# A change to a kernel

A Trainium2 kernel in Tile for eight cores. Each change is traced through the code before it is run; then its result is given, and at the end why.

## The inputs

From the reference program:

~~~python
kernel_name = 'mk_conv_preact_d2_conv_nchw64_r2_4a0ae2'
~~~

The reference program's inputs, by name, type and shape, before any split over the cores:

~~~text
x: bfloat16 [16, 32, 112, 112]
L1_conv_gn1_w: bfloat16 [32]
L1_conv_gn1_b: bfloat16 [32]
L1_conv_conv1_w: bfloat16 [32, 33, 3, 3]
L1_conv_conv1_b: bfloat16 [32]
L1_conv_gn2_w: bfloat16 [32]
L1_conv_gn2_b: bfloat16 [32]
L1_conv_conv2_w: bfloat16 [32, 33, 3, 3]
L1_conv_conv2_b: bfloat16 [32]
L1_conv_gn3_w: bfloat16 [32]
L1_conv_gn3_b: bfloat16 [32]
~~~

## The kernel

This version passes the check below.

~~~python
import numpy as np
import ml_dtypes
from concourse import mybir
import concourse.bass as bass
from concourse.replica_groups import get_dma_mask_from_physical
from concourse.libnrt import logical_to_physical_core_id, PhysicalAddress
F32 = mybir.dt.float32
BF = mybir.dt.bfloat16
ALU = mybir.AluOpType
AF = mybir.ActivationFunctionType
EPS = 1e-5
STEPS = 6
DT = 1.0 / STEPS
ACT_BANKS = (0, 1, 2)
DVE_BANKS = (3, 4, 5, 6)
NPIX = 112 * 112
EB = 8
def input_shard_spec():
    return {"x": (("core_a", "core_b", "hbm"), None, None, None)}
def _consts():
    n = 112
    k = np.arange(n)[:, None].astype(np.float64)
    m = np.arange(n)[None, :].astype(np.float64)
    d = np.cos(np.pi * (2.0 * m + 1.0) * k / (2.0 * n))
    s = np.full((n, 1), np.sqrt(2.0 / n))
    s[0, 0] = np.sqrt(1.0 / n)
    dct_t = (s * d).T
    ch = np.arange(128) % 32
    same = (ch[:, None] == ch[None, :]).astype(np.float32)
    g = np.concatenate([0.25 * same, same / (n * n), 0.25 * same * len(DVE_BANKS) / 7], axis=1).astype(np.float32)
    rep = (np.arange(32)[:, None] == ch[None, :]).astype(np.float32)
    sel = np.zeros((9, 3, 128), np.float32)
    for v in range(3):
        for t in (0, 1, 2):
            sel[3 * t, v, 0] = 1.0
            sel[3 * t + 2, v, 1] = 1.0
        if v == 1:
            sel[0:3, v, 2] = 1.0
            sel[0, v, 3] = -1.0
            sel[2, v, 4] = -1.0
        if v == 2:
            sel[6:9, v, 5] = 1.0
            sel[6, v, 6] = -1.0
            sel[8, v, 7] = -1.0
    ind = np.zeros((8, 6, 120), np.float32)
    for st in range(6):
        t = -st / STEPS
        ind[0, st, 0:8:2] = t
        ind[1, st, 1:8:2] = t
        e = ind[:, st, 8:]
        e[2, :] = t
        e[5, :] = t
        for r in (0, 3, 6):
            e[r, 0] = t
        for r in (1, 4, 7):
            e[r, 111] = t
    bf = ml_dtypes.bfloat16
    return dct_t.astype(bf), g, same.astype(bf), rep.astype(bf), sel.reshape(9, 384).astype(bf), ind.reshape(8, 720).astype(bf)
def kernel(tc, ins, outs):
    nc = tc.nc
    x, out = ins["x"], outs[0]
    PE, V, S, G = nc.tensor, nc.vector, nc.scalar, nc.gpsimd
    c_dct, c_g, c_same, c_rep, c_sel, c_ind = _consts()
    land = nc.dram_tensor("land", [16, 32, 112, 112], BF)
    with tc.sbuf_pool(name="sb", bufs=1) as sb, \
            tc.sbuf_pool(name="sm", bufs=4) as sm, \
            tc.psum_pool(name="psa", bufs=3) as psa, \
            tc.psum_pool(name="psb", bufs=3) as psb, \
            tc.psum_pool(name="pqa", bufs=1) as pqa, \
            tc.psum_pool(name="pqb", bufs=1) as pqb:
        ps, pq = (psa, psb), (pqa, pqb)
        d_dct = nc.inline_tensor(c_dct, name="c_dct")
        d_g = nc.inline_tensor(c_g, name="c_g")
        d_same = nc.inline_tensor(c_same, name="c_same")
        d_rep = nc.inline_tensor(c_rep, name="c_rep")
        d_sel = nc.inline_tensor(c_sel, name="c_sel")
        d_ind = nc.inline_tensor(c_ind, name="c_ind")
        dct = sb.tile([112, 112], BF, name="dct")
        gm = sb.tile([128, 384], F32, name="gm")
        same = sb.tile([128, 128], BF, name="same")
        rep = sb.tile([32, 128], BF, name="rep")
        sel = sb.tile([9, 3, 128], BF, name="sel")
        ind = sb.tile([128, 6, 120], BF, name="ind")
        wraw = [sb.tile([32, 33, 9], BF, name="wraw%d" % i) for i in range(2)]
        par = sb.tile([32, 6], BF, name="par")
        xh = [sb.tile([112, 32, 112], BF, name="xh%d" % i) for i in range(2)]
        xc = [sb.tile([128, 28, 112], BF, name="xc%d" % i) for i in range(2)]
        epst = sb.tile([128, 1], F32, name="epst")
        V.memset(epst[:], EPS)
        zero = sb.tile([128, 1], F32, name="zero")
        V.memset(zero[:], 0.0)
        warm = sb.tile([128, 1], F32, name="warm")
        S.activation(warm[:], epst[:], AF.Sqrt, bias=zero[:])
        G.memset(ind[:], 0.0)
        def load_x(i):
            nc.sync.dma_start(out=xh[i][:], in_=x[i].rearrange("c h w -> h c w"))
            for p in range(4):
                nc.sync.dma_start(out=xc[i][32 * p:32 * p + 32],
                                  in_=x[i].rearrange("c (i p) w -> p c i w", p=4)[p])
        nc.sync.dma_start(out=dct[:], in_=d_dct[:, :])
        load_x(0)
        nc.sync.dma_start(out=gm[:], in_=d_g[:, :])
        nc.sync.dma_start(out=same[:], in_=d_same[:, :])
        nc.sync.dma_start(out=rep[:], in_=d_rep[:, :])
        for j in range(2):
            nc.sync.dma_start(out=wraw[j][:].rearrange("o i t -> o (i t)"),
                              in_=ins["L1_conv_conv%d_w" % (j + 1)][:, :, :, :].rearrange("o i a b -> o (i a b)"))
        for j in range(3):
            nc.gpsimd.dma_start(out=par[:, 2 * j:2 * j + 1],
                                in_=ins["L1_conv_gn%d_w" % (j + 1)][:].rearrange("(c o) -> c o", o=1))
            nc.gpsimd.dma_start(out=par[:, 2 * j + 1:2 * j + 2],
                                in_=ins["L1_conv_gn%d_b" % (j + 1)][:].rearrange("(c o) -> c o", o=1))
        load_x(1)
        nc.sync.dma_start(out=sel[:].rearrange("a b c -> a (b c)"), in_=d_sel[:, :])
        nc.sync.dma_start(out=ind[0:8].rearrange("a b c -> a (b c)"), in_=d_ind[:, :])
        wb, wcor = [], []
        pp = sb.tile([128, 6], F32, name="pp")
        aw = sb.tile([128, 2], F32, name="aw")
        nbw = sb.tile([128, 2], F32, name="nbw")
        sg = sb.tile([128, 2], F32, name="sg")
        up = sb.tile([128, 4], F32, name="up")
        bk = sb.tile([128, 6, 2], F32, name="bk")
        def prep_weights():
            pv = pq[0].tile([128, 512], F32, name="pq")
            PE.matmul(pv[:, 0:6], lhsT=rep[:], rhs=par[:], start=True, stop=True)
            V.tensor_copy(pp[:], pv[:, 0:6])
            V.tensor_scalar(sg[:], pp[:, 0:4:2], 0.0, 2.0, op0=ALU.is_ge, op1=ALU.mult)
            V.tensor_scalar(sg[:], sg[:], -1.0, None, op0=ALU.add)
            V.tensor_tensor(aw[:], pp[:, 0:4:2], sg[:], op=ALU.mult)
            V.tensor_scalar(aw[:], aw[:], 1e-18, None, op0=ALU.max)
            V.reciprocal(nbw[:], aw[:])
            V.scalar_tensor_tensor(nbw[:], in0=nbw[:], scalar=-1.0, in1=pp[:, 1:4:2], op0=ALU.mult, op1=ALU.mult)
            V.tensor_scalar(up[:, 0:2], pp[:, 4:6], DT, None, op0=ALU.mult)
            V.tensor_scalar(up[:, 2:4], up[:, 0:2], sg[:, 0:1], None, op0=ALU.mult)
            V.memset(bk[:, 0], 0.0)
            for k in range(1, 6):
                V.tensor_scalar(bk[:, k, 0:1], up[:, 3:4], float(k), None, op0=ALU.mult)
                V.tensor_scalar(bk[:, k, 1:2], up[:, 3:4], 2.0 * k, None, op0=ALU.mult)
            idn = sb.tile([32, 32], BF, name="idn")
            V.tensor_scalar(idn[:], rep[:, 0:32], sg[0:32, 1:2], None, op0=ALU.mult)
            for j in range(2):
                ident = idn[:] if j == 0 else rep[:, 0:32]
                wp = sb.tile([32, 3, 5, 32], BF, name="wp%d" % j)
                G.memset(wp[:], 0.0)
                for dx in range(3):
                    G.tensor_copy(wp[:, dx, 1:4], wraw[j][:, 1:33, dx:9:3].rearrange("o i k -> o k i"))
                pw = pq[0].tile([128, 512], F32, name="pq")
                for dx in range(3):
                    for jj in range(2):
                        PE.matmul(pw[:, (dx * 2 + jj) * 32:(dx * 2 + jj) * 32 + 32],
                                  lhsT=wp[:, dx, 1 - jj:5 - jj, :], rhs=ident, start=True, stop=True)
                w = sb.tile([128, 3 + j, 3, 64], BF, name="wb%d" % j)
                wv = w[:].rearrange("p v a b -> p v (a b)")
                V.tensor_copy(wv[:, 0], pw[:, 0:192])
                V.tensor_copy(wv[0:64, 1], pw[64:128, 0:192])
                V.tensor_copy(wv[64:128, 1], pw[0:64, 0:192])
                if j == 0:
                    V.tensor_copy(wv[:, 2], wv[:, 1])
                    V.memset(w[0:32, 2, :, 0:32], 0.0)
                    V.memset(w[96:128, 2, :, 32:64], 0.0)
                else:
                    V.tensor_copy(wv[:, 2], wv[:, 0])
                    V.memset(w[0:32, 2, :, 0:32], 0.0)
                    V.tensor_copy(wv[:, 3], wv[:, 1])
                    V.memset(w[32:64, 3, :, 32:64], 0.0)
                wb.append(w)
                pt0 = pq[0].tile([128, 512], F32, name="pq")
                PE.matmul(pt0[0:9, 0:32], lhsT=wraw[j][:, 0, :], rhs=ident, start=True, stop=True)
                w0t = sb.tile([9, 32], BF, name="w0t%d" % j)
                V.tensor_copy(w0t[:], pt0[0:9, 0:32])
                pc = pq[0].tile([128, 512], F32, name="pq")
                for v in range(3):
                    PE.matmul(pc[:, 32 * v:32 * v + 32], lhsT=sel[:, v, :], rhs=w0t[:], start=True, stop=True)
                cs = []
                combos = ((0, 0), (2, 1)) if j == 0 else ((0, 0), (1, 0), (0, 2))
                for ci, (a, b) in enumerate(combos):
                    cw = sb.tile([128, 64], BF, name="cw%d%d" % (j, ci))
                    V.tensor_copy(cw[:, 0:32], pc[:, 32 * a:32 * a + 32])
                    V.tensor_copy(cw[:, 32:64], pc[:, 32 * b:32 * b + 32])
                    cs.append(cw)
                wcor.append(cs)
        def flat(ap):
            return ap.rearrange("p a b -> p (a b)")
        def stat_tail(im, tag, st, sa=None, px=None):
            tag += "ab"[im]
            pt = pq[im].tile([128, 512], F32, name="pq") if px is None else px
            pm = pt[:, 448:450]
            opened = px is not None
            def acc(col, n, lhs, rhs, stop):
                nonlocal opened
                for h in (0, 64):
                    PE.matmul(pm[h:h + 64, col:col + n], lhsT=lhs[:, h:h + 64], rhs=rhs, start=not opened, stop=stop,
                              skip_group_check=True)
                opened = True
            if sa is not None:
                n = len(ACT_BANKS)
                acc(0, 2, gm[:, 128:256], sa[:, n - 1:n + 1], False)
                for k in range(n - 1):
                    acc(0, 1, gm[:, 128:256], sa[:, k:k + 1], False)
            with tc.high_priority():
                mv = sm.tile([128, 2], F32, name="mv" + tag)
                V.bn_aggr(mv[:], st[:].rearrange("p a b -> p (a b)"))
                V.scalar_tensor_tensor(mv[:, 1:2], in0=mv[:, 0:1], scalar=mv[:, 0:1], in1=mv[:, 1:2],
                                       op0=ALU.mult, op1=ALU.add)
                acc(0, 2, gm[:, 0:128] if sa is None else gm[:, 256:384], mv[:], True)
                var = sm.tile([128, 4], F32, name="va" + tag)
                V.tensor_copy(var[:, 3:4], pm[:, 0:1])
                m = var[:, 3:4]
                V.scalar_tensor_tensor(var[:, 0:1], in0=m, scalar=m, in1=pm[:, 1:2],
                                       op0=ALU.mult, op1=ALU.subtract, reverse1=True)
                S.activation(var[:, 1:2], var[:, 0:1], AF.Sqrt, bias=epst[:, 0:1])
                V.reciprocal(var[:, 2:3], var[:, 1:2])
            return m, var
        def threshold(im, tag, sd, k, m):
            tau = sm.tile([128, 2], F32, name="tau" + tag + "ab"[im])
            V.scalar_tensor_tensor(tau[:, 0:1], in0=sd, scalar=nbw[:, k:k + 1], in1=m, op0=ALU.mult, op1=ALU.add)
            return tau
        def scale_weights(im, j, r):
            V.tensor_scalar(ws[im][j][:].rearrange("p v a b -> p (v a b)"), wb[j][:].rearrange("p v a b -> p (v a b)"),
                            r, aw[:, j:j + 1], op0=ALU.mult, op1=ALU.mult)
        yb = [sb.tile([128, 28, 112], BF, name="y%d" % i) for i in range(2)]
        x1b = [sb.tile([128, 28, 112], BF, name="x1%d" % i) for i in range(2)]
        hx = [sb.tile([128, 28, 112], BF, name="hx%d" % i) for i in range(2)]
        pb = [sb.tile([128, 28, 112], BF, name="pb%d" % i) for i in range(2)]
        tb = [sb.tile([128, 28, 112], BF, name="tb%d" % i) for i in range(2)]
        Sn = [[sb.tile([128, 28, 116], BF, name="s%d%d" % (i, k)) for k in range(2)] for i in range(2)]
        Tn = [[sb.tile([128, 28, 116], BF, name="t%d%d" % (i, k)) for k in range(2)] for i in range(2)]
        ws = [[sb.tile([128, 3 + j, 3, 64], BF, name="ws%d%d" % (i, j)) for j in range(2)] for i in range(2)]
        for i in range(2):
            for k in range(2):
                G.memset(Sn[i][k][:, :, 0:2], 0.0)
                G.memset(Sn[i][k][:, :, 114:116], 0.0)
        def norm(src, tau, dst, b0, b1, eng):
            d = dst[:, b0:b1, 2:114]
            if eng == "act":
                S.activation(d, src[:, b0:b1], AF.Relu, bias=tau[:, 1:2])
                return
            V.tensor_scalar(d, src[:, b0:b1], tau[:, 0:1], tau[:, 0:1], op0=ALU.max, op1=ALU.subtract)
        def dma(o, i):
            nc.sync.dma_start(out=o, in_=i)
        def early_y(im):
            s, t = Sn[im][0], Tn[im][0]
            G.tensor_copy(t[64:128, 0:1], s[64:128, 27:28])
            for b0, b1 in ((0, 4), (4, EB)):
                G.tensor_copy(t[0:64, b0:b1], s[0:64, b0:b1])
                a = max(b0, 1)
                G.tensor_copy(t[64:128, a:b1], s[64:128, a - 1:b1 - 1])
        def early_h(im):
            s, t = Sn[im][1], Tn[im][1]
            for b0, b1 in ((0, 4), (4, EB)):
                G.tensor_copy(t[64:128, b0:b1], s[64:128, b0:b1])
                G.tensor_copy(t[0:64, b0:b1], s[0:64, b0 + 1:b1 + 1])
        def late_y(im, b0, b1):
            s, t = Sn[im][0], Tn[im][0]
            dma(t[0:64, b0:b1], s[0:64, b0:b1])
            dma(t[64:128, b0:b1], s[64:128, b0 - 1:b1 - 1])
        def late_h(im, b0, b1):
            s, t = Sn[im][1], Tn[im][1]
            dma(t[64:128, b0:b1], s[64:128, b0:b1])
            e = min(b1, 27)
            dma(t[0:64, b0:e], s[0:64, b0 + 1:e + 1])
            if b1 == 28:
                dma(t[0:64, 27:28], s[0:64, 0:1])
        def conv(im, ci, step, st, sa, px=None):
            s, t = Sn[im][ci], Tn[im][ci]
            w = ws[im][ci]
            src = ((t, 1), (s, 0)) if ci == 0 else ((s, 0), (t, 1))
            corr = step > 0
            iN = ind[:, step, 0:8].rearrange("p (a b) -> p a b", b=2)
            iE = ind[:, step, 8:120]
            h = hx[im]
            for b in range(7):
                pt = ps[im].tile([128, 4, 112], F32, name="pt")
                ops = [[], []]
                for hf in range(2):
                    o = pt[64 * hf:64 * hf + 64]
                    seam = None
                    if hf == 0 and b == 0:
                        seam, wv, cv = 0, 2, wcor[ci][1]
                    elif ci == 1 and hf == 1 and b == 6:
                        seam, wv, cv = 3, 3, wcor[ci][2]
                    tl, wn = src[hf]
                    if seam is None:
                        r0, r1 = 0, 4
                    else:
                        r0, r1 = (1, 4) if seam == 0 else (0, 3)
                        for dx in range(3):
                            ops[hf].append((o[:, seam], w[:, wv, dx], tl[:, 4 * b + seam, dx + 1:dx + 113]))
                        if corr:
                            ops[hf].append((o[:, seam], cv[:], iE))
                    for dx in range(3):
                        ops[hf].append((o[:, r0:r1], w[:, wn, dx], tl[:, 4 * b + r0:4 * b + r1, dx + 1:dx + 113]))
                    if corr:
                        ops[hf].append((o[:, r0:r1, 0:112:111], wcor[ci][0][:], iN[:, r0:r1]))
                for q in range(max(len(ops[0]), len(ops[1]))):
                    for hf in range(2):
                        if q < len(ops[hf]):
                            oo, l, r = ops[hf][q]
                            PE.matmul(oo, lhsT=l, rhs=r, start=q == 0, stop=q == len(ops[hf]) - 1,
                                      skip_group_check=True)
                hb = h[:, 4 * b:4 * b + 4]
                if b in ACT_BANKS:
                    k = ACT_BANKS.index(b)
                    S.activation(hb, pt[:], AF.Copy, accum_out=sa[:, k:k + 1])
                    if b == ACT_BANKS[-1]:
                        S.activation(tb[im][:, 0:4 * b + 4], h[:, 0:4 * b + 4], AF.Square,
                                     accum_out=sa[:, k + 1:k + 2])
                else:
                    S.activation(hb, pt[:], AF.Copy)
                    V.bn_stats(st[:, b - DVE_BANKS[0]], flat(hb))
                if px is not None:
                    pr = pb[im][:, 4 * b:4 * b + 4]
                    G.tensor_tensor(pr, yb[im][:, 4 * b:4 * b + 4], hb, op=ALU.mult)
                    for h0 in (0, 64):
                        PE.matmul(px[h0:h0 + 64, 0:448], lhsT=same[:, h0:h0 + 64], rhs=flat(pr), start=b == 0, stop=b == 6,
                                  skip_group_check=True)
        def image(im):
            X = "ab"[im]
            st = sm.tile([128, 7, 6], F32, name="st" + X)
            for b in range(7):
                V.bn_stats(st[:, b], flat(xc[im][:, 4 * b:4 * b + 4]))
            o1 = sb.tile([112, 112, 32], BF, name="o1" + X)
            for g in range(8):
                pt = ps[im].tile([128, 4, 112], F32, name="pt")
                for c in range(4):
                    PE.matmul(pt[0:112, c], lhsT=xh[im][:, 4 * g + c, :], rhs=dct[:],
                              start=True, stop=True, skip_group_check=True)
                S.activation(o1[:, :, 4 * g:4 * g + 4].rearrange("p k c -> p c k"), pt[0:112], AF.Copy)
            m, vs = stat_tail(im, "x", st)
            yield "dct1"
            x1 = x1b[im]
            st = sm.tile([128, 7, 6], F32, name="st" + X)
            for b in range(7):
                pt = ps[im].tile([128, 4, 112], F32, name="pt")
                for k in range(4):
                    i = 4 * b + k
                    PE.matmul(pt[:, k], lhsT=o1[:, 4 * i:4 * i + 4, :], rhs=dct[:],
                              start=True, stop=True, skip_group_check=True)
                if b == 0:
                    V.memset(pt[0:32, 0, 0:1], 0.0)
                xb = flat(x1[:, 4 * b:4 * b + 4])
                V.scalar_tensor_tensor(xb, in0=flat(pt[:]), scalar=vs[:, 2:3],
                                       in1=flat(xc[im][:, 4 * b:4 * b + 4]), op0=ALU.mult, op1=ALU.add)
                V.bn_stats(st[:, b], xb)
            yield "dct2"
            m, vs = stat_tail(im, "y", st)
            v0 = sm.tile([128, 4], F32, name="v0" + X)
            V.tensor_tensor(v0[:, 0:1], vs[:, 2:3], sg[:, 0:1], op=ALU.mult)
            V.scalar_tensor_tensor(v0[:, 1:2], in0=m, scalar=-1.0, in1=v0[:, 0:1], op0=ALU.mult, op1=ALU.mult)
            y = yb[im]
            for b0, b1 in ((14, 28), (0, 14)):
                V.tensor_scalar(y[:, b0:b1], x1[:, b0:b1], v0[:, 0:1], v0[:, 1:2], op0=ALU.mult, op1=ALU.add)
            V.scalar_tensor_tensor(v0[:, 2:3], in0=vs[:, 0:1], scalar=vs[:, 2:3], in1=vs[:, 2:3],
                                   op0=ALU.mult, op1=ALU.mult)
            sd = sm.tile([128, 2], F32, name="sd" + X)
            S.activation(sd[:, 0:1], v0[:, 2:3], AF.Sqrt, bias=epst[:, 0:1])
            m = zero[:]
            vy = v0[:, 2:3]
            yield "y0"
            for step in range(STEPS):
                last = step == STEPS - 1
                with tc.high_priority():
                    V.reciprocal(sd[:, 1:2], sd[:, 0:1])
                    tau = threshold(im, "u", sd[:, 0:1], 0, m)
                    scale_weights(im, 0, sd[:, 1:2])
                    norm(y, tau, Sn[im][0], 27, 28, "dve")
                    norm(y, tau, Sn[im][0], 0, EB, "dve")
                    early_y(im)
                    for b0, b1 in ((EB, 16), (16, 27)):
                        norm(y, tau, Sn[im][0], b0, b1, "dve")
                        late_y(im, b0, b1 if b1 < 27 else 28)
                if last:
                    V.tensor_scalar(tb[im][:], y[:], sg[:, 0:1], None, op0=ALU.mult)
                    G.tensor_tensor(y[:], tb[im][:], x1[:], op=ALU.add)
                yield "norm1"
                st = sm.tile([128, len(DVE_BANKS), 6], F32, name="sv" + X)
                sa = sm.tile([128, 8], F32, name="sa" + X)
                conv(im, 0, step, st, sa)
                yield "conv1"
                m, vs = stat_tail(im, "c", st, sa)
                with tc.high_priority():
                    tau = threshold(im, "c", vs[:, 1:2], 1, m)
                    norm(hx[im], tau, Sn[im][1], 0, EB + 1, "dve")
                    scale_weights(im, 1, vs[:, 2:3])
                    early_h(im)
                    norm(hx[im], tau, Sn[im][1], EB + 1, 17, "dve")
                    late_h(im, EB, 16)
                    norm(hx[im], tau, Sn[im][1], 17, 28, "dve")
                    late_h(im, 16, 28)
                yield "norm2"
                st = sm.tile([128, len(DVE_BANKS), 6], F32, name="sv" + X)
                sa = sm.tile([128, 8], F32, name="sa" + X)
                px = None if last else pq[im].tile([128, 512], F32, name="pq")
                conv(im, 1, step, st, sa, px)
                yield "conv2"
                m, vs = stat_tail(im, "d", st, sa, px)
                u = 0 if last else 2
                sc = sm.tile([128, 2], F32, name="sc" + X)
                V.tensor_tensor(sc[:, 0:1], vs[:, 2:3], up[:, u:u + 1], op=ALU.mult)
                V.scalar_tensor_tensor(sc[:, 1:2], in0=m, scalar=sc[:, 0:1], in1=up[:, u + 1:u + 2],
                                       op0=ALU.mult, op1=ALU.subtract, reverse1=True)
                if not last:
                    sx = sm.tile([128, 4], F32, name="sx" + X)
                    S.activation(flat(pb[im][:, 0:4]), px[:, 0:448], AF.Copy, scale=2.0 / NPIX, accum_out=sx[:, 0:1])
                    V.scalar_tensor_tensor(sx[:, 1:2], in0=m, scalar=bk[:, step, 1:2], in1=sx[:, 0:1],
                                           op0=ALU.mult, op1=ALU.subtract, reverse1=True)
                    V.scalar_tensor_tensor(sx[:, 2:3], in0=vs[:, 0:1], scalar=sc[:, 0:1], in1=sx[:, 1:2],
                                           op0=ALU.mult, op1=ALU.add)
                    V.scalar_tensor_tensor(sx[:, 3:4], in0=sx[:, 2:3], scalar=sc[:, 0:1], in1=vy,
                                           op0=ALU.mult, op1=ALU.add)
                    vy = sx[:, 3:4]
                    sd = sm.tile([128, 2], F32, name="sd" + X)
                    S.activation(sd[:, 0:1], vy, AF.Sqrt, bias=epst[:, 0:1])
                t = tb[im]
                for ck, (b0, b1) in enumerate(((14, 28), (0, 14))):
                    V.tensor_scalar(t[:, b0:b1], hx[im][:, b0:b1], sc[:, 0:1], sc[:, 1:2], op0=ALU.mult, op1=ALU.add)
                    V.tensor_tensor(y[:, b0:b1], y[:, b0:b1], t[:, b0:b1], op=ALU.add)
                m = bk[:, step + 1, 0:1] if not last else None
                yield "end"
        prep_weights()
        a, b = image(0), image(1)
        for _ in range(5):
            next(a)
        pend = [b, a]
        while pend:
            for g in list(pend):
                if next(g, None) is None:
                    pend.remove(g)
        with tc.collective(replica_groups=[list(range(8))], shared_outs=[land[:]], sems=8) as cc:
            for arm in tc.SwitchCoreId([mybir.EngineType.Pool, mybir.EngineType.SP]):
                rank = arm.logical % 8
                tgt = logical_to_physical_core_id(arm.logical - rank, arm.node_id_4)
                pa = PhysicalAddress.from_phys(tgt, node_id=arm.node_id_4)
                if rank == 0:
                    cc.wait_entry_barrier(synchronizes=[land[:]])
                    for s in range(2):
                        for p in range(4):
                            nc.sync.dma_start(out=out[s].rearrange("c (i p) w -> p c i w", p=4)[p],
                                              in_=yb[s][32 * p:32 * p + 32])
                    for r in range(1, 8):
                        src = logical_to_physical_core_id(arm.logical + r, arm.node_id_4)
                        n = bin(get_dma_mask_from_physical(src, tgt)).count("1")
                        cc.wait_inc(cc.sems[r], 2 * n, acquire=[land[2 * r:2 * r + 2]])
                        nc.sync.dma_start(out=out[2 * r:2 * r + 2].rearrange("b c h w -> (b c) (h w)"),
                                          in_=land[2 * r:2 * r + 2].rearrange("b c h w -> (b c) (h w)"))
                else:
                    m = get_dma_mask_from_physical(int(arm) % 128, tgt)
                    bits = [i for i in range(16) if m >> i & 1]
                    n = len(bits) // 4
                    for s in range(2):
                        cc.remote_dma_fused([bass.RemoteDMATransfer(
                            dma_engine_mask=sum(1 << q for q in bits[n * p:n * p + n]),
                            srcs=[yb[s][32 * p:32 * p + 32].rearrange("c i w -> c (i w)")],
                            dsts=[bass.Dst(land[2 * rank + s].rearrange("c (i p) w -> p c i w", p=4)[p],
                                           rid=pa.rid, pnc=pa.pnc, write_sem=cc.sems[rank].sem)],
                            alu_op=bass.HOSTGEN_ALU_COPY) for p in range(4)])
~~~

## The check

Each version is built for the chip and then run in the instruction-level simulator with its race detector on. The run must end, and the outputs must be finite and agree with the reference within bounds. A version can fail by a data race, a semaphore race, a deadlock, NaN or inf, wrong values, a read of memory that it has not written, or a refusal by the build. The simulator fills memory that was never written with NaN and refuses most reads of bytes that still belong to an earlier tile. Tile gives a tile its slot at its first write; tiles of one tag take their slots in the order in which the code first writes them, while other ready work may be reordered; a deadlock over slots is found when the kernel is built.

## Change 1, to the kernel above

~~~diff
--- before.py
+++ after.py
@@ -11,8 +11,10 @@
 EPS = 1e-5
 STEPS = 6
 DT = 1.0 / STEPS
-ACT_BANKS = (0, 1, 2)
-DVE_BANKS = (3, 4, 5, 6)
+ORDER = ((1, 2, 3, 4, 5, 6, 0), (0, 1, 2, 3, 4, 5, 6))
+N_ACT = 3
+N_DVE = 7 - N_ACT
+DVE_PROD = (2, 4)
 NPIX = 112 * 112
 EB = 8
 def input_shard_spec():
@@ -27,7 +29,7 @@
     dct_t = (s * d).T
     ch = np.arange(128) % 32
     same = (ch[:, None] == ch[None, :]).astype(np.float32)
-    g = np.concatenate([0.25 * same, same / (n * n), 0.25 * same * len(DVE_BANKS) / 7], axis=1).astype(np.float32)
+    g = np.concatenate([0.25 * same, same / (n * n), 0.25 * same * N_DVE / 7], axis=1).astype(np.float32)
     rep = (np.arange(32)[:, None] == ch[None, :]).astype(np.float32)
     sel = np.zeros((9, 3, 128), np.float32)
     for v in range(3):
@@ -193,7 +195,7 @@
                               skip_group_check=True)
                 opened = True
             if sa is not None:
-                n = len(ACT_BANKS)
+                n = N_ACT
                 acc(0, 2, gm[:, 128:256], sa[:, n - 1:n + 1], False)
                 for k in range(n - 1):
                     acc(0, 1, gm[:, 128:256], sa[:, k:k + 1], False)
@@ -212,12 +214,14 @@
                 V.reciprocal(var[:, 2:3], var[:, 1:2])
             return m, var
         def threshold(im, tag, sd, k, m):
-            tau = sm.tile([128, 2], F32, name="tau" + tag + "ab"[im])
+            tau = sm.tile([128, 1], F32, name="tau" + tag + "ab"[im])
             V.scalar_tensor_tensor(tau[:, 0:1], in0=sd, scalar=nbw[:, k:k + 1], in1=m, op0=ALU.mult, op1=ALU.add)
             return tau
         def scale_weights(im, j, r):
-            V.tensor_scalar(ws[im][j][:].rearrange("p v a b -> p (v a b)"), wb[j][:].rearrange("p v a b -> p (v a b)"),
-                            r, aw[:, j:j + 1], op0=ALU.mult, op1=ALU.mult)
+            q = sm.tile([128, 1], F32, name="q%d" % j + "ab"[im])
+            V.tensor_tensor(q[:], r, aw[:, j:j + 1], op=ALU.mult)
+            S.activation(ws[im][j][:].rearrange("p v a b -> p (v a b)"), wb[j][:].rearrange("p v a b -> p (v a b)"),
+                         AF.Copy, scale=q[:, 0:1])
         yb = [sb.tile([128, 28, 112], BF, name="y%d" % i) for i in range(2)]
         x1b = [sb.tile([128, 28, 112], BF, name="x1%d" % i) for i in range(2)]
         hx = [sb.tile([128, 28, 112], BF, name="hx%d" % i) for i in range(2)]
@@ -228,39 +232,30 @@
         ws = [[sb.tile([128, 3 + j, 3, 64], BF, name="ws%d%d" % (i, j)) for j in range(2)] for i in range(2)]
         for i in range(2):
             for k in range(2):
-                G.memset(Sn[i][k][:, :, 0:2], 0.0)
-                G.memset(Sn[i][k][:, :, 114:116], 0.0)
-        def norm(src, tau, dst, b0, b1, eng):
-            d = dst[:, b0:b1, 2:114]
-            if eng == "act":
-                S.activation(d, src[:, b0:b1], AF.Relu, bias=tau[:, 1:2])
-                return
-            V.tensor_scalar(d, src[:, b0:b1], tau[:, 0:1], tau[:, 0:1], op0=ALU.max, op1=ALU.subtract)
+                for t in (Sn[i][k], Tn[i][k]):
+                    G.memset(t[:, :, 0:2], 0.0)
+                    G.memset(t[:, :, 114:116], 0.0)
+        def norm(src, tau, dst, s0, d0, n, lo=0, hi=128):
+            V.tensor_scalar(dst[lo:hi, d0:d0 + n, 2:114], src[lo:hi, s0:s0 + n], tau[lo:hi, 0:1], tau[lo:hi, 0:1],
+                            op0=ALU.max, op1=ALU.subtract)
         def dma(o, i):
             nc.sync.dma_start(out=o, in_=i)
-        def early_y(im):
-            s, t = Sn[im][0], Tn[im][0]
-            G.tensor_copy(t[64:128, 0:1], s[64:128, 27:28])
-            for b0, b1 in ((0, 4), (4, EB)):
-                G.tensor_copy(t[0:64, b0:b1], s[0:64, b0:b1])
+        def pool(o, i):
+            G.tensor_copy(o, i)
+        def shift(im, ci, b0, b1, cp):
+            s, t = Sn[im][ci], Tn[im][ci]
+            if ci == 0:
+                cp(t[0:64, b0:b1], s[0:64, b0:b1])
                 a = max(b0, 1)
-                G.tensor_copy(t[64:128, a:b1], s[64:128, a - 1:b1 - 1])
-        def early_h(im):
-            s, t = Sn[im][1], Tn[im][1]
-            for b0, b1 in ((0, 4), (4, EB)):
-                G.tensor_copy(t[64:128, b0:b1], s[64:128, b0:b1])
-                G.tensor_copy(t[0:64, b0:b1], s[0:64, b0 + 1:b1 + 1])
-        def late_y(im, b0, b1):
-            s, t = Sn[im][0], Tn[im][0]
-            dma(t[0:64, b0:b1], s[0:64, b0:b1])
-            dma(t[64:128, b0:b1], s[64:128, b0 - 1:b1 - 1])
-        def late_h(im, b0, b1):
-            s, t = Sn[im][1], Tn[im][1]
-            dma(t[64:128, b0:b1], s[64:128, b0:b1])
-            e = min(b1, 27)
-            dma(t[0:64, b0:e], s[0:64, b0 + 1:e + 1])
-            if b1 == 28:
-                dma(t[0:64, 27:28], s[0:64, 0:1])
+                cp(t[64:128, a:b1], s[64:128, a - 1:b1 - 1])
+                if b0 == 0:
+                    cp(t[64:128, 0:1], s[64:128, 27:28])
+            else:
+                cp(t[64:128, b0:b1], s[64:128, b0:b1])
+                e = min(b1, 27)
+                cp(t[0:64, b0:e], s[0:64, b0 + 1:e + 1])
+                if b1 == 28:
+                    cp(t[0:64, 27:28], s[0:64, 0:1])
         def conv(im, ci, step, st, sa, px=None):
             s, t = Sn[im][ci], Tn[im][ci]
             w = ws[im][ci]
@@ -269,7 +264,7 @@
             iN = ind[:, step, 0:8].rearrange("p (a b) -> p a b", b=2)
             iE = ind[:, step, 8:120]
             h = hx[im]
-            for b in range(7):
+            for n, b in enumerate(ORDER[ci]):
                 pt = ps[im].tile([128, 4, 112], F32, name="pt")
                 ops = [[], []]
                 for hf in range(2):
@@ -299,21 +294,26 @@
                             PE.matmul(oo, lhsT=l, rhs=r, start=q == 0, stop=q == len(ops[hf]) - 1,
                                       skip_group_check=True)
                 hb = h[:, 4 * b:4 * b + 4]
-                if b in ACT_BANKS:
-                    k = ACT_BANKS.index(b)
-                    S.activation(hb, pt[:], AF.Copy, accum_out=sa[:, k:k + 1])
-                    if b == ACT_BANKS[-1]:
-                        S.activation(tb[im][:, 0:4 * b + 4], h[:, 0:4 * b + 4], AF.Square,
-                                     accum_out=sa[:, k + 1:k + 2])
+                if n < N_ACT:
+                    S.activation(hb, pt[:], AF.Copy, accum_out=sa[:, n:n + 1])
+                    if n == N_ACT - 1:
+                        b0 = 4 * ORDER[ci][0]
+                        S.activation(pb[im][:, b0:b0 + 4 * N_ACT], h[:, b0:b0 + 4 * N_ACT], AF.Square,
+                                     accum_out=sa[:, n + 1:n + 2])
+                elif n == 6:
+                    V.bn_stats(st[:, n - N_ACT], flat(pt[:]))
+                    S.activation(hb, pt[:], AF.Copy)
                 else:
                     S.activation(hb, pt[:], AF.Copy)
-                    V.bn_stats(st[:, b - DVE_BANKS[0]], flat(hb))
+                    V.bn_stats(st[:, n - N_ACT], flat(hb))
                 if px is not None:
-                    pr = pb[im][:, 4 * b:4 * b + 4]
-                    G.tensor_tensor(pr, yb[im][:, 4 * b:4 * b + 4], hb, op=ALU.mult)
+                    e = V if b in DVE_PROD else G
+                    e.tensor_tensor(tb[im][:, 4 * b:4 * b + 4], yb[im][:, 4 * b:4 * b + 4], hb, op=ALU.mult)
+            if px is not None:
+                for b in range(7):
                     for h0 in (0, 64):
-                        PE.matmul(px[h0:h0 + 64, 0:448], lhsT=same[:, h0:h0 + 64], rhs=flat(pr), start=b == 0, stop=b == 6,
-                                  skip_group_check=True)
+                        PE.matmul(px[h0:h0 + 64, 0:448], lhsT=same[:, h0:h0 + 64], rhs=flat(tb[im][:, 4 * b:4 * b + 4]),
+                                  start=b == 0, stop=b == 6, skip_group_check=True)
         def image(im):
             X = "ab"[im]
             st = sm.tile([128, 7, 6], F32, name="st" + X)
@@ -359,36 +359,48 @@
             yield "y0"
             for step in range(STEPS):
                 last = step == STEPS - 1
+                SN, TN = Sn[im][0], Tn[im][0]
                 with tc.high_priority():
+                    tau = threshold(im, "u", sd[:, 0:1], 0, m)
                     V.reciprocal(sd[:, 1:2], sd[:, 0:1])
-                    tau = threshold(im, "u", sd[:, 0:1], 0, m)
                     scale_weights(im, 0, sd[:, 1:2])
-                    norm(y, tau, Sn[im][0], 27, 28, "dve")
-                    norm(y, tau, Sn[im][0], 0, EB, "dve")
-                    early_y(im)
-                    for b0, b1 in ((EB, 16), (16, 27)):
-                        norm(y, tau, Sn[im][0], b0, b1, "dve")
-                        late_y(im, b0, b1 if b1 < 27 else 28)
+                    norm(y, tau, SN, 3, 3, 5)
+                    norm(y, tau, TN, 4, 4, 4, 0, 64)
+                    norm(y, tau, TN, 3, 4, 4, 64, 128)
+                    if step == 0:
+                        upd = lambda b0, b1: None
+                    upd(10, 19)
+                    norm(y, tau, SN, 8, 8, 11)
+                    shift(im, 0, 8, 12, pool)
+                    shift(im, 0, 12, 19, dma)
+                    upd(19, 28)
+                    norm(y, tau, SN, 19, 19, 9)
+                    shift(im, 0, 19, 28, dma)
+                    norm(y, tau, SN, 0, 0, 3)
+                    shift(im, 0, 0, 4, dma)
                 if last:
                     V.tensor_scalar(tb[im][:], y[:], sg[:, 0:1], None, op0=ALU.mult)
                     G.tensor_tensor(y[:], tb[im][:], x1[:], op=ALU.add)
                 yield "norm1"
-                st = sm.tile([128, len(DVE_BANKS), 6], F32, name="sv" + X)
+                st = sm.tile([128, N_DVE, 6], F32, name="sv" + X)
                 sa = sm.tile([128, 8], F32, name="sa" + X)
                 conv(im, 0, step, st, sa)
                 yield "conv1"
                 m, vs = stat_tail(im, "c", st, sa)
+                SN, TN, h = Sn[im][1], Tn[im][1], hx[im]
                 with tc.high_priority():
+                    scale_weights(im, 1, vs[:, 2:3])
                     tau = threshold(im, "c", vs[:, 1:2], 1, m)
-                    norm(hx[im], tau, Sn[im][1], 0, EB + 1, "dve")
-                    scale_weights(im, 1, vs[:, 2:3])
-                    early_h(im)
-                    norm(hx[im], tau, Sn[im][1], EB + 1, 17, "dve")
-                    late_h(im, EB, 16)
-                    norm(hx[im], tau, Sn[im][1], 17, 28, "dve")
-                    late_h(im, 16, 28)
+                    norm(h, tau, SN, 0, 0, 5)
+                    norm(h, tau, TN, 1, 0, 4, 0, 64)
+                    norm(h, tau, TN, 0, 0, 4, 64, 128)
+                    norm(h, tau, SN, 5, 5, 8)
+                    shift(im, 1, 4, 8, pool)
+                    norm(h, tau, SN, 13, 13, 15)
+                    shift(im, 1, 8, 16, dma)
+                    shift(im, 1, 16, 28, dma)
                 yield "norm2"
-                st = sm.tile([128, len(DVE_BANKS), 6], F32, name="sv" + X)
+                st = sm.tile([128, N_DVE, 6], F32, name="sv" + X)
                 sa = sm.tile([128, 8], F32, name="sa" + X)
                 px = None if last else pq[im].tile([128, 512], F32, name="pq")
                 conv(im, 1, step, st, sa, px)
@@ -411,10 +423,15 @@
                     vy = sx[:, 3:4]
                     sd = sm.tile([128, 2], F32, name="sd" + X)
                     S.activation(sd[:, 0:1], vy, AF.Sqrt, bias=epst[:, 0:1])
-                t = tb[im]
-                for ck, (b0, b1) in enumerate(((14, 28), (0, 14))):
-                    V.tensor_scalar(t[:, b0:b1], hx[im][:, b0:b1], sc[:, 0:1], sc[:, 1:2], op0=ALU.mult, op1=ALU.add)
-                    V.tensor_tensor(y[:, b0:b1], y[:, b0:b1], t[:, b0:b1], op=ALU.add)
+                def upd(b0, b1, sc=sc):
+                    t = hx[im][:, b0:b1]
+                    V.tensor_scalar(t, hx[im][:, b0:b1], sc[:, 0:1], sc[:, 1:2], op0=ALU.mult, op1=ALU.add)
+                    V.tensor_tensor(y[:, b0:b1], y[:, b0:b1], t, op=ALU.add)
+                with tc.high_priority():
+                    upd(0, 10)
+                    if last:
+                        upd(10, 19)
+                        upd(19, 28)
                 m = bk[:, step + 1, 0:1] if not last else None
                 yield "end"
         prep_weights()
~~~

### Trace

1. Hunks in order.
 - Constants: `ORDER`, `N_ACT = 3`, `N_DVE = 4` and `DVE_PROD` replace the bank tuples. `gm`'s third block uses `N_DVE`.
 - `stat_tail`: `n = N_ACT`.
 - `threshold`: tau becomes [128,1].
 - `scale_weights`: new sm tags q0a, q1a, q0b, q1b; the weight scaling moves to ScalarE.
 - Pads of `Tn` are now memset as well as those of `Sn`.
 - `norm` takes a source row, a destination row, a count and a partition range. `shift` replaces early/late copies.
 - `conv`: bank order, Square scratch in `pb`, products in `tb`, `bn_stats` from PSUM for n = 6, px matmuls moved after the bank loop.
 - `image`: T rows partly written by VectorE; the y update is split and deferred through `upd`.

2. Statistics bookkeeping. For ci = 0 the order is 1,2,3,4,5,6,0. Trips n = 0,1,2 write sa columns 0,1,2 from banks 1,2,3. At n = 2, `b0 = 4`, so Square reads h rows 4:16, exactly those banks, into sa column 3. `acc(0, 2, ..., sa[:, n - 1:n + 1], False)` takes columns 2 and 3, and the loop adds columns 0 and 1. Trips 3 to 6 write st[0..3] from banks 4,5,6,0, so `bn_aggr` sees four full, equal-sized entries weighted by 4/7. For ci = 1, b0 = 0 and rows are 0:12. The counts agree with [128, 4, 6] and with `gm`.

3. Trip n = 6: `V.bn_stats(st[:, n - N_ACT], flat(pt[:]))` then `S.activation(hb, pt[:], AF.Copy)`. Could the two reads collide? The Trainium skill's PSUM page counts read against read on one bank × quadrant as a collision. Both are accesses to one `pt` tile of 1792 bytes, one bank, and Tile serializes a same-bank pair of two engines within a tensor. The VectorE instruction has one PSUM input and an SBUF output, which is legal. The statistics now come from unrounded fp32, a difference of bf16 rounding averaged over 448 values.

4. `S.activation(..., AF.Copy, scale=q[:, 0:1])`: is a pointer scale legal? The ScalarE page allows scale as a [128,1] per-partition pointer, and no pointer bias is given. q is [128,1] fp32, first written by `V.tensor_tensor(q[:], r, aw[:, j:j + 1], ...)`. r is `sd[:, 1:2]`, written by the reciprocal just above it; for j = 1 it is `vs[:, 2:3]`. Both have a writer first. Putting `threshold` before the reciprocal is harmless, since it reads column 0 only.

5. T coverage for ci = 0. The norm writes T[0:64] rows 4:8 from y 4:8 and T[64:128] rows 4:8 from y 3:7. The old rule was t[64:128,a] = s[64:128,a-1], so row 4 takes 3: matched. `shift` covers 8:12 (upper half from s 7:11), 12:19 (s 11:18), 19:28 (s 18:27) and 0:4 (upper rows 1:4 from s 0:3, row 0 from s row 27). S rows are normed as 3:8, 8:19, 19:28, 0:3, each before the shift that reads it. Rows 0..27 are all covered.

6. T coverage for ci = 1. T[0:64] rows 0:4 come from h 1:5, T[64:128] rows 0:4 from h 0:4. Pool rows 4:8 read s 4:8 and 5:9, available after the norms of 0:5 and 5:13. DMA rows 8:16 read s up to row 16, after the norm of 13:28. Rows 16:28 give lower rows 16:27 from s 17:28, plus row 27 from s row 0. This is the earlier mapping.

7. Pads. Direct T norms write only columns 2:114, while conv reads 1:113, 2:114 and 3:115. Who writes columns 1 and 114 of T rows 4:8? `for t in (Sn[i][k], Tn[i][k])` memsets 0:2 and 114:116 in every row. Nothing unwritten remains.

8. Deferred update. In step 0 `upd` is the empty lambda; y is complete from "y0". At the end of step k, `upd(0, 10)` runs. Step k+1's first norms read y rows 3:8, all below 10. Then `upd(10, 19)` precedes the norm of 8:19 and `upd(19, 28)` the norm of 19:28. Rows 0:3 are already updated. Does the closure see the wrong sc? `sc=sc` binds it, and sc's tag has four buffers at one tile per step. Does conv1 overwrite hx first? Both updates are traced before `conv(im, 0, ...)`, so Tile's WAR edge holds it. The in-place `V.tensor_scalar` has identical input and output patterns, not a shifted overlap.

9. Last step. The step-4 update is finished in the norm block before `V.tensor_scalar(tb[im][:], y[:], sg...)` reads all of y. y becomes sg·y + x1, px is None so no product reads it, and the end runs rows 0:10, 10:19, 19:28: all 28. Output DMAs read yb after that.

10. px grouping. `start=b == 0` now comes after all seven convs. Could `stat_tail`'s start=False matmuls on columns 448:450 of the same bank run before that clear? If so, the clear would lose partial sums. They are traced after the px matmuls, in the same tile and bank, and Tile gives two TensorE instructions on a bank queue order. Also b = 0's product depends only on bank 0, evacuated first, whereas the final accumulation needs bank 6. Start clears the bits per half's quadrants; the first `acc` then overwrites and later ones add. The later read `px[:, 0:448]` follows stop at b = 6.

11. Scratch reuse. `tb` holds products until px matmuls read them; the next writer is the next conv 2 or the last step's tensor_scalar, both tracked. `pb` receives Square output, then `flat(pb[im][:, 0:4])`; nobody reads either. `DVE_PROD` products have two SBUF inputs both starting at partition 0. Norms on 64:128 use tau[64:128], the same start.

12. Slots. pq has one buffer per image; "c"'s pt is finished before norm2, px is first written later, and the next pq tile follows px's last read. No pq or pt tile's last access needs the next tile of its tag, and the sm tags have four buffers each, so a cycle is unlikely. The q tags are tiny beside the large image tiles, which leave tens of KiB free.

13. Weighing. No fault emerged. The riskiest new access is the late px start beside `pm` in one bank, closed by the same-bank TensorE queue order and the trace order; next is the deferred `upd`, closed by `sc=sc` and its place before each norm. The forecast is a pass.

Verdict before the run: it passes the check (chance of passing: 88 in 100).

### Result

The version passed the check.

## Why change 1 passed

A near version read memory that it had not written, or went out of bounds:

~~~text
concourse.bass_interp.WorkerFailure: Worker process crashed during simulation: 1 (exit code 1), 2 (exit code 1), 3 (exit code 1), 4 (exit code 1), 5 (exit code 1), 6 (exit code 1), 7 (exit code 1), 8 (exit code 1)
Worker 1 raised RuntimeError: Attempt to read data for sbuf tensor t00_176 (id: 42) accessed memory that's partially uninitialized
(The other workers' errors are in this exception's `raised`, and on stderr.)
~~~

From that version to this one:

~~~diff
--- before.py
+++ after.py
@@ -233,6 +233,7 @@
         for i in range(2):
             for k in range(2):
-                G.memset(Sn[i][k][:, :, 0:2], 0.0)
-                G.memset(Sn[i][k][:, :, 114:116], 0.0)
+                for t in (Sn[i][k], Tn[i][k]):
+                    G.memset(t[:, :, 0:2], 0.0)
+                    G.memset(t[:, :, 114:116], 0.0)
         def norm(src, tau, dst, s0, d0, n, lo=0, hi=128):
             V.tensor_scalar(dst[lo:hi, d0:d0 + n, 2:114], src[lo:hi, s0:s0 + n], tau[lo:hi, 0:1], tau[lo:hi, 0:1],
@@ -372,8 +373,8 @@
                     norm(y, tau, SN, 8, 8, 11)
                     shift(im, 0, 8, 12, pool)
-                    shift(im, 0, 12, 20, dma)
+                    shift(im, 0, 12, 19, dma)
                     upd(19, 28)
                     norm(y, tau, SN, 19, 19, 9)
-                    shift(im, 0, 20, 28, dma)
+                    shift(im, 0, 19, 28, dma)
                     norm(y, tau, SN, 0, 0, 3)
                     shift(im, 0, 0, 4, dma)
@@ -424,5 +425,5 @@
                     S.activation(sd[:, 0:1], vy, AF.Sqrt, bias=epst[:, 0:1])
                 def upd(b0, b1, sc=sc):
-                    t = tb[im][:, b0:b1]
+                    t = hx[im][:, b0:b1]
                     V.tensor_scalar(t, hx[im][:, b0:b1], sc[:, 0:1], sc[:, 1:2], op0=ALU.mult, op1=ALU.add)
                     V.tensor_tensor(y[:, b0:b1], y[:, b0:b1], t, op=ALU.add)
~~~

The place where this change could most easily break is the pad columns of `Tn`. The kernel before the change filled T only by whole-row copies from `Sn`, so T's columns 0:2 and 114:116 arrived with the copy. After the change, T rows 4:8 (conv 1) and 0:4 (conv 2) come from `norm`, which writes only columns `2:114`. conv reads `tl[:, ..., dx + 1:dx + 113]`, so columns 1 and 114 too. The line that keeps this right is `for t in (Sn[i][k], Tn[i][k]):` over the two memsets.

The near version memset `Sn` only, and its run stopped with "Attempt to read data for sbuf tensor t00_176 ... partially uninitialized". The printed name matches `name="t%d%d"` for image 0, k = 0, the T of conv 1. The rule comes from the check: memory never written may as a rule not be read.

The near diff also moves a shift boundary from 20 to 19. With 12:20, the upper half reads s rows 11:19 but the lower half reads s row 19 before `norm(y, tau, SN, 19, 19, 9)` writes it. In step 0 columns 2:114 of that row are unwritten too, but in an S tile, which the message does not name; conv 1 reads the T row copied from it only in bank 4, and `ORDER[0]` starts with bank 1, whose T rows 4:8 lack the pads. The `tb` to `hx` edit in `upd` touches no unwritten bytes.

The trace in hindsight. The forecast was right. Step 7 decided it: it asked who writes columns 1 and 114 of T rows 4:8 and found the memset. Steps 5 and 6 recount correctly: T rows 0..27 covered, each shift behind its norms, with 12:19 needing S rows up to 18. Step 13 misplaced the risk, "the late px start beside `pm`"; the near version shows the pads were the fragile access, though the px doubt is closed by the order of the same tile's matmuls. Step 12's "leave tens of KiB free" gives no sum, so it rests on a guess; the build settles space. Step 4's pointer scale on Copy is accepted by the simulator; no chip run.

To carry over. When a tile that was filled by copying whole padded rows is instead written by an operation covering only the interior columns, check who now writes the pad columns its readers touch, and check each copy's last source row against the write that precedes it.
